# A change to a kernel

A Trainium2 kernel in raw Bass. Each change is traced through the code before it is run; then its result is given, and at the end why.

## The inputs

The reference program's inputs, by name, type and shape:

~~~text
x: float32 [32, 64, 128]
ctx_768: float32 [32, 64, 96]
L0_attn_key_param_tokens: float32 [512, 128]
L0_attn_value_param_tokens: float32 [512, 128]
L0_xattn_Wq: float32 [128, 1024]
L0_xattn_Wk: float32 [96, 1024]
L0_xattn_Wv: float32 [96, 1024]
L0_xattn_Wo: float32 [1024, 128]
L0_xattn_bo: float32 [128]
L0_ffn_W1: float32 [8, 128, 512]
L0_ffn_b1: float32 [8, 512]
L0_ffn_W2: float32 [8, 512, 128]
L0_ffn_b2: float32 [8, 128]
L0_ffn_Wr: float32 [128, 8]
L0_ffn_br: float32 [8]
~~~

## The kernel

This version passes the check below. Parts that the changes do not touch are left out, as marked.

~~~python
import math
from contextlib import ExitStack
import concourse.bass as bass
from concourse import mybir
ALU = mybir.AluOpType
ACT = mybir.ActivationFunctionType
F32 = mybir.dt.float32
F32R = mybir.dt.float32r
BF16 = mybir.dt.bfloat16
I32 = mybir.dt.int32
U32 = mybir.dt.uint32
AX = mybir.AxisListType
P = 128
EPS = 1e-5
def build_program(nc, x, ctx, key, value, wq, wk, wv, wo, bo, w1, b1, w2, b2, wr, br, out):
    B, L, D = x.shape
    C = ctx.shape[2]
    S = key.shape[0]
    INNER = wq.shape[1]
    DH = 64
    H = INNER // DH
    HP = H // 2
    E, _, F = w1.shape
    T = B * L
    NT = T // P
    SC = S // P
    FC = F // P
    NB = T // 512
    CB = T // 256
    assert D == P and L == DH and H * DH == INNER and T % 512 == 0
    U = 6
    TILES = NT + E - 1
    ROUNDS = -(-TILES // U)
    LAST = TILES - U * (ROUNDS - 1)
    REGION = T + P
    SPARE = TILES - NT
    PADS = 3
    ROW = D + 4
    GATE, TOKEN = D, D + 1
    EW = F + FC + D
    SCALE = 1.0 / 8.0
# ... lines 42 to 44 left out
    routed = nc.dram_tensor("routed_rows", [E * REGION + SPARE * P, ROW], F32).ap()
    es = ExitStack()
    with es:
        def sb(name, shape, dt=F32):
            return es.enter_context(nc.sbuf_tensor(name, shape, dt))
        def pb(name, shape):
            return es.enter_context(nc.psum_tensor(name, shape, F32))
        def sem(name):
            return es.enter_context(nc.semaphore(name))
# ... lines 54 to 75 left out
        a_hi = sb("a_hi", [C, 2, HP, D], F32R)
        a_lo = sb("a_lo", [C, 2, HP, D], F32R)
# ... lines 78 to 92 left out
        kp_all = sb("kp_all", [P, 2, H, 256])
# ... lines 94 to 135 left out
        place = sb("place", [P, E])
# ... lines 137 to 154 left out
        def part(*shape):
            size = math.prod(shape)
            at, taken[0] = taken[0], taken[0] + size
            assert taken[0] <= 2 * H * 256
            flat = kf[:, at:at + size]
            if len(shape) == 1:
                return flat
            if len(shape) == 2:
                return flat.rearrange("p (a n) -> p a n", n=shape[1])
            return flat.rearrange("p (a c n) -> p a c n", c=shape[1], n=shape[2])
        xs = part(U, ROW)
        token = part(U, 1)
# ... lines 167 to 178 left out
        b4 = pb("b4", [P, 512])
# ... lines 180 to 182 left out
        bank = [b01[:, 0:512], b01[:, 512:1024], b23[:, 0:512], b23[:, 512:1024],
                b4[:, :], b5[:, :], b6[:, :], b7[:, :]]
        o2_bank, lg_bank, rank_bank = bank[7][:, 256:384], bank[7][:, 384:392], bank[7][:, 400:408]
        kz_bank = (bank[4], bank[5], bank[6])
        sc_bank = (bank[2], bank[3], bank[0])
        s_ps = b01[:, :].rearrange("p (h k) -> p h k", k=L)
# ... lines 189 to 203 left out
        b1t_ps, b1t_ok = sem("b1t_ps"), sem("b1t_ok")
        ctxt_ps, ctxt_ok, ctxt_hi_ok, ctxt_lo_ok = sem("ctxt_ps"), sem("ctxt_ok"), sem("ctxt_hi_ok"), sem("ctxt_lo_ok")
        kz_ps, kz_ok, z_ok = sem("kz_ps"), sem("kz_ok"), sem("z_ok")
        x1t_ok, s_ready, max_ok, sub_ok, exp_ok, sum_ok, pinv_ok, pn_ok = (
            sem("x1t_ok"), sem("s_ready"), sem("max_ok"), sem("sub_ok"), sem("exp_ok"), sem("sum_ok"),
# ... lines 209 to 227 left out
        CONSTS = 12
        def wait(eng, s, n):
            if not isinstance(n, int) or n > 0:
                eng.wait_ge(s, n)
        def waits_apart(eng, *waits):
            counts = [n if isinstance(n, int) else eng.to_reg(n) for _, n in waits]
            eng.wait_ge(const_ok, 1)
            for (s, _), n in zip(waits, counts):
                wait(eng, s, n)
        def tiles(eng, slot):
            for u in range(U):
                slot(0, u)
            with eng.Fori(1, ROUNDS - 1) as i:
                for u in range(U):
                    slot(i, u)
            for u in range(LAST):
                slot(ROUNDS - 1, u)
        def group(block, s, at):
            g = 4 + 8 * (s % 2) + at
            return block + 1 + g // 16, (s // 2 + 1 + g // 16) % 2, g % 16
        def groups_made(last, s):
            return 8 if not last or s == 0 else (4 if s == 1 else 0)
        def kz_of(g):
            return kz_bank[(g + 4) % 8 % 3]
        def z_copy(copy, n, q, g, b, h2, *how):
            pair, four = (g - 8) // 4, (g - 8) % 4
            src = kz_of(g)[L * b:L * (b + 1), 256 * h2:256 * (h2 + 1)].rearrange("p (c d) -> p c d", d=D)
            return copy(z_all[L * h2:L * (h2 + 1), q, pair, b, 2 * four:2 * four + 2, :], src, *how)
        def z_done(block, g):
            return 4 * (block + g // 16) + max(0, (g % 16 - 8) // 2 + 1)
        def ahead(i, u, n):
            if isinstance(i, int) and U * i + u + n >= TILES:
                return None
            return i + (u + n) // U, (u + n) % U
        def back(i, u, n):
            return (i, u - n) if u >= n else (i - 1, u - n + U)
        block = es.enter_context(nc.Block())
        @block.sync
        def _(sp):
            sp.dma_start(key_in[:, :, :], key.rearrange("(c p) d -> p c d", p=P)).then_inc(key_in_ok, 16)
# ... lines 268 to 290 left out
            def ctx_load(n, slot):
                sp.wait_ge(ctxt_ps, n - 1)
                sp.dma_start(ctx_in[:, slot, :, :],
                             cf[bass.ds(n * 256, 256), :].rearrange("(c p) d -> p c d", p=P)
                             ).then_inc(ctx_in_ok[slot], 16)
            with sp.Fori(0, (CB - 2) // 2) as i:
                ctx_load(2 * i + 2, 0)
                ctx_load(2 * i + 3, 1)
            sp.wait_ge(pad_at_ok, 1)
            for e in range(E):
                at = sp.value_load(pad_at[0:1, e:e + 1], min_val=e * REGION, max_val=e * REGION + T + P - PADS * P)
                sp.dma_start(routed[bass.ds(at, PADS * P), :].rearrange("(c p) r -> p c r", p=P), pad_row[:, :, :]
                             ).then_inc(pad_ok, 16)
            sp.wait_ge(table_ok, 1)
            sp.wait_ge(spare_ok, 16 * SPARE)
            for n in range(2):
                sp.wait_ge(scat_ok[n], 16 * (NT // 2))
            def tile_load(i, u):
                wait(sp, token_ok, U * i + u - U + 1)
                at = sp.value_load(row_of[0:1, bass.ds(U * i + u, 1)], min_val=0,
                                   max_val=E * REGION + (SPARE - 1) * P)
                sp.dma_start(xs[:, u, :], routed[bass.ds(at, P), :]).then_inc(xs_ok[u], 16)
            tiles(sp, tile_load)
            for u in range(U):
                sp.wait_ge(out_ok[u], 16 * (ROUNDS if u < LAST else ROUNDS - 1))
        @block.gpsimd
        def _(pl):
            g = nc.gpsimd
# ... lines 319 to 329 left out
            g.iota(pad_row[:, :, TOKEN].bitcast(I32), [[0, PADS]], base=2 * T, channel_multiplier=0
                   ).then_inc(const_ok, 1)
            g.iota(token_no[:, :], [[P, NT]], base=0, channel_multiplier=1).then_inc(const_ok, 1)
            g.iota(expert_no[:, :], [[1, E]], base=0, channel_multiplier=0,
                   allow_small_or_imprecise_dtypes=True).then_inc(const_ok, 1)
# ... lines 335 to 349 left out
            def norm_inverses(n):
                pl.wait_ge(ssv_ok, n + 1)
                wait(pl, r1_ok, n)
                g.tensor_tensor(inv[:, :], ssv[:, :], minus_half[:, :], ALU.pow).then_inc(inv_ok, 1)
            def scales1(n):
                pl.wait_ge(mv1_ok, n + 1)
                g.tensor_tensor(ve1[:, :], mv1[:, :, 1], eps[:, :], ALU.add).then_inc(ve1_ok, 1)
                pl.wait_ge(ve1_ok, n + 1)
                wait(pl, x1_ok, n)
                g.tensor_tensor(rs1[:, :], ve1[:, :], minus_half[:, :], ALU.pow).then_inc(rs1_ok, 1)
            def add_bias(n):
                pl.wait_ge(x1_ok, n + 1)
                g.tensor_tensor(x1b_all[:, 4 * n:4 * n + 4, :], x1[:, n % 2, :, :],
                                bo_all[:, :].unsqueeze(1).broadcast_to([P, 4, D]), ALU.add).then_inc(x1b_ok, 1)
# ... lines 364 to 369 left out
            def x1t_copy(p, s):
                wait(pl, s_ready, p - 1)
                src = x1t_all[:, P * p:P * (p + 1)] if isinstance(p, int) else x1t_all[:, bass.ds(p * P, P)]
                g.tensor_copy(x1t[:, s % 2, :], src).then_inc(x1t_ok, 1)
            def rstd(p):
                pl.wait_ge(mv2_ok, p + 1)
                g.tensor_tensor(ve2[:, :], mv2[:, 1:2], eps[:, 0:1], ALU.add).then_inc(ve2_ok, 1)
                pl.wait_ge(ve2_ok, p + 1)
                g.tensor_tensor(rs2[:, :], ve2[:, :], minus_half[:, 0:1], ALU.pow).then_inc(rs2_ok, 1)
            def scatter(p, s):
                if isinstance(p, int) and p == NT - 2:
                    pl.wait_ge(pad_ok, 16 * E)
                waits_apart(pl, (row_ok, p + 1), (pos_ok, p + 1))
                g.indirect_dma_start(out=routed,
                                     out_offset=bass.IndirectOffsetOnAxis(ap=posi[:, s % 2:s % 2 + 1].bitcast(U32), axis=0),
                                     in_=row[:, s % 2, :], in_offset=None, bounds_check=last_routed,
                                     oob_is_err=False).then_inc(scat_ok[s % 2], 16)
            def slot(p, s, last=False):
                if not (isinstance(p, int) and p == 0):
                    scatter(p - 1, s - 1)
                rstd(p)
                if not (last and s >= 2):
                    x1t_copy(p + 2, s)
# ... lines 393 to 403 left out
            def scatter_out(i, u):
                waits_apart(pl, (o3_ok, U * i + u + 1))
                g.indirect_dma_start(out=of,
                                     out_offset=bass.IndirectOffsetOnAxis(ap=token[:, u, :].bitcast(U32), axis=0),
                                     in_=ot[:, u, :], in_offset=None, bounds_check=last_token,
                                     oob_is_err=False).then_inc(out_ok[u], 16)
            def slot(i, u):
                if not (isinstance(i, int) and U * i + u < 2):
                    scatter_out(*back(i, u, 2))
                pl.wait_ge(mv3_ok, U * i + u + 1)
                g.tensor_tensor(ve3[:, u % 3, :], mv3[:, u % 3, 1:2], eps[:, 0:1], ALU.add).then_inc(ve3_ok, 1)
                pl.wait_ge(ve3_ok, U * i + u + 1)
                g.tensor_tensor(rs3[:, u % 3, :], ve3[:, u % 3, :], minus_half[:, 0:1], ALU.pow).then_inc(rs3_ok, 1)
            tiles(pl, slot)
            scatter_out(ROUNDS - 1, LAST - 2)
            scatter_out(ROUNDS - 1, LAST - 1)
        @block.tensor
        def _(pe):
            mm = nc.tensor.matmul
# ... lines 423 to 427 left out
            def x_transposes(n):
                pe.wait_ge(x_in_ok[n], 16)
                wait(pe, x_lo_ok, n)
                for c in range(4):
                    t = nc.tensor.transpose(bank[1][:, P * c:P * (c + 1)], x_in[:, n, c, :], ident[:, :])
                t.then_inc(xt_ps, 1)
# ... lines 434 to 449 left out
            def square_sums(n):
                pe.wait_ge(sqsum_ok, 3 * (n + 1))
                wait(pe, ssv_ok, n)
                for t in range(4):
                    m = mm(bank[6][:, t:t + 1], ss_sb[:, n % 2, P * t:P * (t + 1)], ones[:, :], start=True, stop=True)
                m.then_inc(ss_ps, 1)
# ... lines 456 to 465 left out
            def x1_transposes(n):
                pe.wait_ge(x1_ok, n + 1)
                wait(pe, x1t_all_ok, n)
                for c in range(4):
                    t = nc.tensor.transpose(bank[7][:, P * c:P * (c + 1)], x1[:, n % 2, c, :], ident[:, :])
                t.then_inc(x1t_ps, 1)
# ... lines 472 to 484 left out
            for i in range(6):
# ... lines 486 to 493 left out
                for c in range(4):
                    at = (4 * (i % 2) + c) * P
                    t = nc.tensor.transpose(bank[i % 2][:, P * c:P * c + rows], w[:, at:at + P], ident[0:rows, 0:rows])
                t.then_inc(wt_ps, 1)
            def products(what, i):
                half, h2 = i // 2, i % 2
                o = bank[2 + i]
                if what:
                    pe.wait_ge(a_lo_ok, i + 1)
                elif i < 2:
                    pe.wait_ge(gelu_ok, SC * NB)
                else:
                    pe.wait_ge(r1_ok, NB)
                for c in range(4):
                    hp = 4 * half + c
                    rows = slice(DH * h2, DH * (h2 + 1))
                    left = (wkt, wvt)[what][rows, hp, :]
                    right = (wqt, wo_in)[what][rows, hp, :]
                    m = mm(o[0:C, P * c:P * (c + 1)], left, right, start=True, stop=True)
                m.then_inc(ab_ps, 1)
            def ctx_transposes(n, slot, p=None):
                pe.wait_ge(ctx_in_ok[slot], 8 * (n - slot) + 16)
                wait(pe, ctxt_ok, n)
                if p is None:
                    pe.wait_ge(x1t_all_ok, NB - 1)
                else:
                    pe.wait_ge(r2_ok, p + 1)
                for c in range(2):
                    t = nc.tensor.transpose(bank[7][0:C, P * c:P * (c + 1)], ctx_in[:, slot, c, :], ident[:, :])
                t.then_inc(ctxt_ps, 1)
            def kz_free(n, g):
                at = (g + 4) % 8
                was = g - (3 if at >= 3 else (2, 2, 5)[at])
                if isinstance(n, int) and 16 * n + was < 0:
                    return
                wait(pe, kz_ok, 16 * n + was + 1)
                if was % 16 >= 8 and was % 2 == 0:
                    wait(pe, z_ok, z_done(n, was))
            def keys_values(n, q, g):
                if g == 0:
                    pe.wait_ge(ctxt_lo_ok, n + 1)
                kz_free(n, g)
                o = kz_of(g)
                if g < 8:
                    for c in range(2):
                        ah, al = a_hi[:, c, g, :], a_lo[:, c, g, :]
                        half = o[:, 256 * c:256 * (c + 1)]
                        mm(half, ah, ctxt_hi[:, q, :], start=True, stop=False)
                        mm(half, ah, ctxt_lo[:, q, :], start=False, stop=False)
                        m = mm(half, al, ctxt_hi[:, q, :], start=False, stop=True)
                else:
                    pair, four = (g - 8) // 4, (g - 8) % 4
                    hi, lo = ctxt_hi[:, q, P * pair:P * (pair + 1)], ctxt_lo[:, q, P * pair:P * (pair + 1)]
                    bh, bl = b_hi[:, :, 2 * four:2 * four + 2, :], b_lo[:, :, 2 * four:2 * four + 2, :]
                    o = o.rearrange("p (a c d) -> p a c d", a=2, c=2)
                    mm(o, hi, bh, start=True, stop=False)
                    mm(o, hi, bl, start=False, stop=False)
                    m = mm(o, lo, bh, start=False, stop=True)
                m.then_inc(kz_ps, 1)
            def cross_scores(p, s):
                q, j = s // 2 % 2, s % 2
                pe.wait_ge(x1t_ok, p + 1)
                wait(pe, sub_ok, p)
                pe.wait_ge(kz_ok, 8 * (p - j) + 8)
                for half in range(2):
                    for b in range(2):
                        at = P * j + L * b
                        m = mm(bank[half][L * b:L * (b + 1), :].rearrange("q (h k) -> q h k", k=L),
                               x1t[:, s % 2, L * b:L * (b + 1)], kp_all[:, q, 8 * half:8 * half + 8, at:at + L],
                               start=True, stop=True)
                m.then_inc(s_ready, 1)
            def prob_transposes(p):
                pe.wait_ge(pn_ok, p + 1)
                wait(pe, pt_ok, p)
                for c in range(HP):
                    t = nc.tensor.transpose(pt_ps[:, c, :], pn_sb[:, 2 * c:2 * c + 2, :].rearrange("p a k -> p (a k)"),
                                            ident[:, :])
                t.then_inc(pt_ready, 1)
            def attend(p, s):
                q, j = s // 2 % 2, s % 2
                pe.wait_ge(pt_ok, p + 1)
                wait(pe, place_ok, p)
                pe.wait_ge(kz_ok, 8 * p + 12 - 4 * j)
                pe.wait_ge(z_ok, 2 * p + 2)
                for c in range(HP):
                    for b in range(2):
                        m = mm(o2_bank[L * b:L * (b + 1), :], pt_sb[:, c, L * b:L * (b + 1)],
                               z_all[:, q, j, b, c, :], start=(c == 0), stop=(c == HP - 1))
                m.then_inc(o2_ps, 1)
            def x2_transpose(p, j, has_ctx):
                pe.wait_ge(x2_ok, p + 1)
                if isinstance(p, int) and p == NT - 2:
                    pe.wait_ge(pad_at_ok, 1)
                if has_ctx is not None:
                    pe.wait_ge(ctxt_ok, has_ctx + 1)
                nc.tensor.transpose(bank[7][:, 0:P], row[:, j, 0:D], ident[:, :]).then_inc(x2t_ps, 1)
            def router_logits(p):
                pe.wait_ge(x2t_ok, p + 1)
                mm(lg_bank, x2t[:, :], wr_sb[:, :], start=True, stop=True).then_inc(lg_ps, 1)
            def ranks(p):
                pe.wait_ge(oh_ok, p + 1)
                wait(pe, seen_up, p)
                o = rank_bank
                mm(o, before_b[:, :], oh_b[:, :], start=True, stop=False)
                mm(o, ones_b[:, :], seen_b[:, :], start=False, stop=True).then_inc(rank_ps, 1)
            def expert_counts(pairs):
                pe.wait_ge(seen_up, pairs)
                if pairs < NT:
                    pe.wait_ge(r2_ok, pairs + 1)
                mm(rank_bank, ones_b[:, :], seen_b[:, :], start=True, stop=True).then_inc(count_ps, 1)
            def slot(p, s, last=False):
                j = s % 2
                def kz(*places):
                    for at in places:
                        if at < groups_made(last, s):
                            keys_values(*group(blk(p), s, at))
                prob_transposes(p)
                if not (isinstance(p, int) and p == 0):
                    ranks(p - 1)
                if not (last and s == 3):
                    cross_scores(p + 1, s + 1)
                kz(0, 1)
                attend(p, s)
                if last and s == 2:
                    expert_counts(NT - 2)
                kz(2)
                has_ctx = j == 0 and not last
                if has_ctx:
                    ctx_transposes(blk(p) + 2, (s // 2) % 2, p)
                kz(3, 4, 5)
                x2_transpose(p, j, blk(p) + 2 if has_ctx else None)
                kz(6)
                router_logits(p)
                kz(7)
            def blk(p):
                return p // 2 if isinstance(p, int) else blk_of[0]
            blk_of = [None]
            pe.wait_ge(wt_ok, 4)
# ... lines 632 to 638 left out
            ctx_transposes(1, 1)
            products(1, 2)
            products(1, 3)
            pe.wait_ge(small_in_ok, 64)
            nc.tensor.transpose(bank[0][:, 0:E * FC], b1_in[:, :], ident[0:E * FC, 0:E * FC]).then_inc(b1t_ps, 1)
            pe.wait_ge(ctxt_ok, 2)
            x1_transposes(NB - 1)
            pe.wait_ge(b_lo_ok, 4)
            pe.wait_ge(ssv_ok, NB)
            for g in range(9):
                keys_values(0, 0, g)
            cross_scores(0, 0)
            for g in range(9, 16):
                keys_values(0, 0, g)
            for g in range(4):
                keys_values(1, 1, g)
            for s in range(4):
                slot(s, s)
            with pe.Fori(1, NT // 4 - 1) as i:
                for s in range(4):
                    blk_of[0] = 2 * i + s // 2
                    slot(4 * i + s, s)
            for s in range(4):
                slot(NT - 4 + s, s, last=True)
            ranks(NT - 1)
            expert_counts(NT)
            def transpose_rows(i, u):
                pe.wait_ge(xs_ok[u], 16 * (i + 1))
                nc.tensor.transpose(bank[u % 2][:, 0:P], xs[:, u, 0:D], ident[:, :]).then_inc(xst_ps, 1)
            def hidden(i, u):
                t = U * i + u
                pe.wait_ge(ew_ok, t + 1)
                pe.wait_ge(xst_ok, t + 1)
                for c in range(FC):
                    m = mm(bank[2 + u % 2][:, P * c:P * (c + 1)], ew[:, u, P * c:P * (c + 1)], xst[:, u % 2, :],
                           start=True, stop=True)
                m.then_inc(h_ps, 1)
            def project(i, u, e):
                t = U * i + u
                pe.wait_ge(h_ok, FC * (t + 1))
                wait(pe, yb_ok, t - 1)
                for c in range(FC):
                    m = mm(bank[4 + u % 2][:, 0:D], ht[:, u % 2, c, :], w2_all[:, bass.ds(e, 1), c, :],
                           start=(c == 0), stop=(c == FC - 1))
                m.then_inc(y_ps, 1)
            def slot(i, u):
                e = pe.value_load(expert_of[0:1, bass.ds(U * i + u, 1)], min_val=0, max_val=E - 1)
                if ahead(i, u, 2):
                    transpose_rows(*ahead(i, u, 2))
                if ahead(i, u, 1):
                    hidden(*ahead(i, u, 1))
                project(i, u, e)
# ... lines 691 to 695 left out
            tiles(pe, slot)
        @block.scalar
        def _(act):
            a = nc.scalar.activation
            def split_x(n):
                act.wait_ge(xt_ps, n + 1)
                wait(act, sc_ps, SC * n)
                a(x_hi, bank[1], ACT.Copy).then_inc(x_hi_ok, 1)
            def gelu(n, c):
                i = SC * n + c
                act.wait_ge(sc_ps, i + 1)
                if c == 0:
                    wait(act, o1_ps, n - 1)
                a(g_sb[:, n % 2, c, :], sc_bank[i % 3], ACT.Gelu).then_inc(gelu_ok, 1)
            def square(n, c):
                act.wait_ge(gelu_ok, SC * n + c + 1)
                wait(act, sqsum_ok, 3 * n)
                a(sq_sb[:, c, :], g_sb[:, n % 2, c, :], ACT.Square).then_inc(sq_ok, 1)
            def x1t_copy(n):
                act.wait_ge(x1t_ps, n + 1)
                a(x1t_all[:, 512 * n:512 * (n + 1)], bank[7], ACT.Copy).then_inc(x1t_all_ok, 1)
            act.wait_ge(seen_ok, 5)
            a(table_in[:, :], eps[:, 0:1], ACT.Gelu)
            split_x(0)
# ... lines 720 to 730 left out
            for i in range(6):
                act.wait_ge(wt_ps, i + 1)
                dst, rows = ((wqt, P), (wkt, C), (wvt, C))[i // 2]
                a(dst[:, 4 * (i % 2):4 * (i % 2) + 4, :],
                  bank[i % 2].rearrange("p (c n) -> p c n", n=P)[:, :, 0:rows], ACT.Copy).then_inc(wt_ok, 1)
                if i == 3:
                    x1t_copy(NB - 2)
            def ab_copy(i):
                act.wait_ge(ab_ps, i + 1)
                half, h2 = i // 2 % 2, i % 2
                src = bank[2 + i % 4][0:C, :].rearrange("c (a d) -> c a d", d=D)
                if i < 4:
                    a(a_hi[:, h2, 4 * half:4 * half + 4, :], src, ACT.Copy).then_inc(a_hi_ok, 1)
                else:
                    a(b_hi[:, h2, 4 * half:4 * half + 4, :], src, ACT.Copy).then_inc(b_ok, 1)
            def ctx_copy(n, slot):
                act.wait_ge(ctxt_ps, n + 1)
                a(ctxt[:, slot, :], bank[7][0:C, 0:256], ACT.Copy).then_inc(ctxt_ok, 1)
            for i in range(4):
                ab_copy(i)
            a(table_in[:, :], eps[:, 0:1], ACT.Exp)
            ctx_copy(0, 0)
            ab_copy(4)
            ab_copy(5)
            ctx_copy(1, 1)
            ab_copy(6)
            ab_copy(7)
            act.wait_ge(b1t_ps, 1)
            a(ew_all[:, :, F:F + FC], bank[0][:, 0:E * FC].rearrange("p (e c) -> p e c", c=FC), ACT.Copy
              ).then_inc(b1t_ok, 1)
            x1t_copy(NB - 1)
            def kz_copy(n, q, g):
                act.wait_ge(kz_ps, 16 * n + g + 1)
                src = kz_of(g)
                if g < 8:
                    m = a(kp_all[:, q, 2 * g:2 * g + 2, :], src.rearrange("p (c t) -> p c t", t=256), ACT.Copy)
                else:
                    for b in range(1 - g % 2, 2):
                        for h2 in range(2):
                            m = z_copy(a, n, q, g, b, h2, ACT.Copy)
                m.then_inc(kz_ok, 1)
            def exps(p):
                act.wait_ge(sub_ok, p + 1)
                wait(act, pn_ok, p)
                a(pe_sb[:, :, :], ps_sb[:, :, :], ACT.Exp, scale=SCALE).then_inc(exp_ok, 1)
            def gate_exp(p):
                act.wait_ge(ld_ok, p + 1)
                wait(act, row_ok, p)
                a(lexp[:, :], ld[:, :], ACT.Exp, accum_out=lsum[:, :]).then_inc(lsum_ok, 1)
            def prob_copy(p):
                act.wait_ge(pt_ready, p + 1)
                a(pt_sb[:, :, :], pt_ps, ACT.Copy).then_inc(pt_ok, 1)
            def x2t_copy(p):
                act.wait_ge(x2t_ps, p + 1)
                a(x2t[:, :], bank[7][:, 0:P], ACT.Copy).then_inc(x2t_ok, 1)
            def slot(p, s, n, last=False):
                def kz(*places):
                    for at in places:
                        if at < groups_made(last, s):
                            kz_copy(*group(n, s, at))
                prob_copy(p)
                kz(0)
                if not (isinstance(p, int) and p == 0):
                    gate_exp(p - 1)
                kz(1)
                if not (last and s == 3):
                    exps(p + 1)
                kz(2)
                if s % 2 == 0 and not last:
                    ctx_copy(n + 2, (s // 2) % 2)
                kz(3, 4, 5)
                x2t_copy(p)
                kz(6, 7)
            for g in range(16):
                if g == 12:
                    exps(0)
                kz_copy(0, 0, g)
            for g in range(4):
                kz_copy(1, 1, g)
            for s in range(4):
                slot(s, s, s // 2)
            with act.Fori(1, NT // 4 - 1) as i:
                for s in range(4):
                    slot(4 * i + s, s, 2 * i + s // 2)
            for s in range(4):
                slot(NT - 4 + s, s, (NT - 4 + s) // 2, last=True)
            gate_exp(NT - 1)
            def transposed_copy(i, u):
                t = U * i + u
                act.wait_ge(xst_ps, t + 1)
                wait(act, h_ps, t - 1)
                a(xst[:, u % 2, :], bank[u % 2][:, 0:P], ACT.Copy).then_inc(xst_ok, 1)
            def gelus(i, u):
                t = U * i + u
                act.wait_ge(h_ps, t + 1)
                wait(act, y_ps, t - 1)
                for c in range(FC):
                    a(ht[:, u % 2, c, :], bank[2 + u % 2][:, P * c:P * (c + 1)], ACT.Gelu,
                      bias=ew[:, u, F + c:F + c + 1]).then_inc(h_ok, 1)
            def slot(i, u):
                if ahead(i, u, 2):
                    transposed_copy(*ahead(i, u, 2))
                if ahead(i, u, 1):
                    gelus(*ahead(i, u, 1))
# ... lines 835 to 837 left out
            gelus(0, 0)
            tiles(act, slot)
        @block.vector
        def _(dve):
            v = nc.vector
# ... lines 843 to 846 left out
            def split_x(n):
                dve.wait_ge(x_hi_ok, n + 1)
                wait(dve, sc_ps, SC * n)
                v.tensor_tensor(x_lo, bank[1], x_hi.bitcast(F32), ALU.subtract).then_inc(x_lo_ok, 1)
            def mean_squares(n):
                dve.wait_ge(ss_ps, n + 1)
                wait(dve, inv_ok, n)
                v.tensor_scalar(ssv[:, :], bank[6][:, 0:4], 1.0 / S, None, ALU.mult).then_inc(ssv_ok, 1)
# ... lines 855 to 871 left out
            def norm1(n):
                dve.wait_ge(rs1_ok, n + 1)
                wait(dve, x1t_ps, n - 1)
                wait(dve, x1b_ok, n - 1)
                for t in range(4):
                    m = v.tensor_scalar(x1[:, n % 2, t, :], r1[:, t, :], mv1[:, t, 0:1], rs1[:, t:t + 1],
                                        ALU.subtract, ALU.mult)
                m.then_inc(x1_ok, 1)
            def add_squares(n, step):
                if step < 2:
                    dve.wait_ge(sq_ok, SC * n + 2 * step + 2)
                    v.tensor_tensor(sq2[:, step, :], sq_sb[:, 2 * step, :], sq_sb[:, 2 * step + 1, :], ALU.add
                                    ).then_inc(sqsum_ok, 1)
                else:
                    dve.wait_ge(sqsum_ok, 3 * n + 2)
                    wait(dve, ss_ps, n - 1)
                    v.tensor_tensor(ss_sb[:, n % 2, :], sq2[:, 0, :], sq2[:, 1, :], ALU.add).then_inc(sqsum_ok, 1)
# ... lines 889 to 905 left out
            norm1(NB - 1)
            for i in range(4):
                dve.wait_ge(a_hi_ok, i + 1)
                half, h2 = i // 2, i % 2
                v.tensor_tensor(a_lo[:, h2, 4 * half:4 * half + 4, :],
                                bank[2 + i][0:C, :].rearrange("c (a d) -> c a d", d=D),
                                a_hi[:, h2, 4 * half:4 * half + 4, :].bitcast(F32), ALU.subtract).then_inc(a_lo_ok, 1)
            def split_ctx(n, slot):
                dve.wait_ge(ctxt_ok, n + 1)
                wait(dve, kz_ps, 16 * (n - 1))
                v.tensor_copy(ctxt_hi[:, slot, :], ctxt[:, slot, :]).then_inc(ctxt_hi_ok, 1)
                dve.wait_ge(ctxt_hi_ok, n + 1)
                v.tensor_tensor(ctxt_lo[:, slot, :], ctxt[:, slot, :], ctxt_hi[:, slot, :].bitcast(F32), ALU.subtract
                                ).then_inc(ctxt_lo_ok, 1)
            for i in range(4):
                if i % 2 == 0:
                    split_ctx(i // 2, i // 2)
                dve.wait_ge(b_ok, i + 1)
                half, h2 = i // 2, i % 2
                v.tensor_tensor(b_lo[:, h2, 4 * half:4 * half + 4, :],
                                bank[2 + i][0:C, :].rearrange("c (a d) -> c a d", d=D),
                                b_hi[:, h2, 4 * half:4 * half + 4, :].bitcast(F32), ALU.subtract).then_inc(b_lo_ok, 1)
            def z_part(n, q, g):
                dve.wait_ge(kz_ps, 16 * n + g + 1)
                z_copy(v.tensor_copy, n, q, g, 0, 0)
                z_copy(v.tensor_copy, n, q, g, 0, 1).then_inc(z_ok, 1)
            def heads(t):
                return t[:, :].unsqueeze(2).broadcast_to([P, H, L])
            def maxes(p):
                dve.wait_ge(s_ready, p + 1)
                v.reduce_max(smax[:, :], s_ps, AX.X).then_inc(max_ok, 1)
            def subtract_max(p):
                dve.wait_ge(max_ok, p + 1)
                wait(dve, exp_ok, p)
                v.tensor_tensor(ps_sb[:, :, :], s_ps, heads(smax), ALU.subtract).then_inc(sub_ok, 1)
            def sums(p):
                dve.wait_ge(exp_ok, p + 1)
                v.reduce_sum(psum_l[:, :], pe_sb[:, :, :], AX.X).then_inc(sum_ok, 1)
            def normalise(p):
                dve.wait_ge(sum_ok, p + 1)
                v.reciprocal(pinv[:, :], psum_l[:, :]).then_inc(pinv_ok, 1)
                dve.wait_ge(pinv_ok, p + 1)
                wait(dve, pt_ready, p)
                v.tensor_tensor(pn_sb[:, :, :], pe_sb[:, :, :], heads(pinv), ALU.mult).then_inc(pn_ok, 1)
            def at(tensor, p):
                return tensor[:, p, :] if isinstance(p, int) else tensor[:, bass.ds(p, 1), :]
            def stats2(p):
                dve.wait_ge(o2_ps, p + 1)
                v.tensor_tensor(r2[:, :], o2_bank, at(x1b_all, p), ALU.add).then_inc(r2_ok, 1)
                dve.wait_ge(r2_ok, p + 1)
                v.bn_stats(st2[:, :], r2[:, :]).then_inc(st2_ok, 1)
                waits_apart(dve, (x2_ok, p), (st2_ok, p + 1))
                v.bn_aggr(mv2[:, :], st2[:, :]).then_inc(mv2_ok, 1)
            def norm2(p, s):
                dve.wait_ge(rs2_ok, p + 1)
                if not (isinstance(p, int) and p < 2):
                    dve.wait_ge(scat_ok[s % 2], 8 * (p - s % 2))
                v.tensor_scalar(row[:, s % 2, 0:D], r2[:, :], mv2[:, 0:1], rs2[:, :], ALU.subtract, ALU.mult
                                ).then_inc(x2_ok, 1)
            def choose(p):
                dve.wait_ge(lg_ps, p + 1)
                v.tensor_tensor(lg[:, :], lg_bank, br_all[:, :], ALU.add).then_inc(lg_ok, 1)
                waits_apart(dve, (lg_ok, p + 1))
                v.max(lmax[:, :], lg[:, :]).then_inc(lmax_ok, 1)
                waits_apart(dve, (lmax_ok, p + 1))
                v.max_index(lidx[:, :], lmax[:, :], lg[:, :]).then_inc(lidx_ok, 1)
                v.tensor_scalar(ld[:, :], lg[:, :], lmax[:, 0:1], None, ALU.subtract).then_inc(ld_ok, 1)
                dve.wait_ge(lidx_ok, p + 1)
                v.tensor_copy(lidf[:, :], lidx[:, 0:1]).then_inc(lidf_ok, 1)
                dve.wait_ge(lidf_ok, p + 1)
                wait(dve, rank_ps, p)
                v.tensor_scalar(oh_b[:, :], expert_no[:, :], lidf[:, :], None, ALU.is_equal).then_inc(oh_ok, 1)
            def read_ranks(p):
                dve.wait_ge(rank_ps, p + 1)
                v.tensor_tensor(place[:, :], rank_bank, region_base[:, :], ALU.add).then_inc(place_ok, 1)
                v.tensor_tensor(seen_b[:, :], seen_b[:, :], oh_b[:, :], ALU.add).then_inc(seen_up, 1)
            def finish_row(p, s):
                dve.wait_ge(place_ok, p + 1)
                v.tensor_tensor(placed[:, :], place[:, :], oh_b[:, :], ALU.mult).then_inc(placed_ok, 1)
                dve.wait_ge(lsum_ok, p + 1)
                v.reciprocal(row[:, s % 2, GATE:GATE + 1], lsum[:, :])
                src = token_no[:, p:p + 1] if isinstance(p, int) else token_no[:, bass.ds(p, 1)]
                v.tensor_copy(row[:, s % 2, TOKEN:TOKEN + 1].bitcast(I32), src).then_inc(row_ok, 1)
                dve.wait_ge(placed_ok, p + 1)
                v.reduce_sum(posf[:, :], placed[:, :], AX.X).then_inc(placed2, 1)
                dve.wait_ge(placed2, p + 1)
                v.tensor_copy(posi[:, s % 2:s % 2 + 1], posf[:, :]).then_inc(pos_ok, 1)
            def slot(p, s, n, last=False):
                more = not (last and s == 3)
                first = isinstance(p, int) and p == 0
                def z_at(at):
                    if (at >= 4) == (s % 2 == 0) and at < groups_made(last, s):
                        z_part(*group(n, s, at))
                if not first:
                    read_ranks(p - 1)
                if more:
                    maxes(p + 1)
                    subtract_max(p + 1)
                z_at(0)
                if not first:
                    finish_row(p - 1, (s - 1) % 2)
                stats2(p)
                if last and s == 2:
                    dve.wait_ge(count_ps, 1)
                    v.tensor_tensor(pad_at[:, :], rank_bank[0:1, :], region_base[0:1, :], ALU.add
                                    ).then_inc(pad_at_ok, 1)
                if more:
                    sums(p + 1)
                z_at(2)
                norm2(p, s)
                if more:
                    normalise(p + 1)
                z_at(4)
                if s % 2 == 0 and not last:
                    split_ctx(n + 2, (s // 2) % 2)
                z_at(6)
                choose(p)
            maxes(0)
            z_part(0, 0, 8)
            subtract_max(0)
            z_part(0, 0, 10)
            sums(0)
            z_part(0, 0, 12)
            normalise(0)
            z_part(0, 0, 14)
            for s in range(4):
                slot(s, s, s // 2)
            with dve.Fori(1, NT // 4 - 1) as i:
                for s in range(4):
                    slot(4 * i + s, s, 2 * i + s // 2)
            for s in range(4):
                slot(NT - 4 + s, s, (NT - 4 + s) // 2, last=True)
            read_ranks(NT - 1)
            finish_row(NT - 1, 1)
            steps = [0]
            def step(ins):
                steps[0] += 1
                ins.then_inc(tab, 1)
                dve.wait_ge(tab, steps[0])
# ... lines 1045 to 1066 left out
            def expert_load(i, u):
                return dve.value_load(expert_of[0:1, bass.ds(U * i + u, 1)], min_val=0, max_val=E - 1)
            def expert_copy(i, u, e):
                wait(dve, h_ok, FC * (U * i + u - U + 1))
                v.tensor_copy(ew[:, u, :], ew_all[:, bass.ds(e, 1), :]).then_inc(ew_ok, 1)
            def scales3(i, u):
                waits_apart(dve, (st3_ok, U * i + u + 1))
                v.bn_aggr(mv3[:, u % 3, :], st3[:, u % 3, :]).then_inc(mv3_ok, 1)
            def norm3(i, u):
                dve.wait_ge(rs3_ok, U * i + u + 1)
                v.tensor_scalar(ot[:, u, :], r3[:, u % 3, :], mv3[:, u % 3, 0:1], rs3[:, u % 3, :],
                                ALU.subtract, ALU.mult).then_inc(o3_ok, 1)
            def slot(i, u):
                t, b = U * i + u, u % 2
                after = ahead(i, u, 4)
                if after:
                    e = expert_load(*after)
                dve.wait_ge(y_ps, t + 1)
                v.tensor_tensor(yb[:, b, :], bank[4 + b][:, 0:D], ew[:, u, F + FC:EW], ALU.add).then_inc(yb_ok, 1)
                if not (isinstance(i, int) and t < 1):
                    scales3(*back(i, u, 1))
                if after:
                    expert_copy(*after, e)
                dve.wait_ge(yb_ok, t + 1)
                v.scalar_tensor_tensor(r3[:, u % 3, :], yb[:, b, :], xs[:, u, GATE:GATE + 1], xs[:, u, 0:D],
                                       ALU.mult, ALU.add).then_inc(r3_ok, 1)
                if not (isinstance(i, int) and i == 0):
                    dve.wait_ge(out_ok[u], 16 * i)
                v.tensor_copy(token[:, u, :], xs[:, u, TOKEN:TOKEN + 1]).then_inc(token_ok, 1)
                if not (isinstance(i, int) and t < 2):
                    norm3(*back(i, u, 2))
                dve.wait_ge(r3_ok, t + 1)
                v.bn_stats(st3[:, u % 3, :], r3[:, u % 3, :]).then_inc(st3_ok, 1)
# ... lines 1100 to 1105 left out
_INS = ["x", "ctx_768", "L0_attn_key_param_tokens", "L0_attn_value_param_tokens", "L0_xattn_Wq", "L0_xattn_Wk",
        "L0_xattn_Wv", "L0_xattn_Wo", "L0_xattn_bo", "L0_ffn_W1", "L0_ffn_b1", "L0_ffn_W2", "L0_ffn_b2",
        "L0_ffn_Wr", "L0_ffn_br"]
def kernel(**inputs):
# ... lines 1110 to 1115 left out
    for name in _INS:
        a = np.ascontiguousarray(inputs[name])
        arrays[f"in_{name}"] = a
        args.append(nc.dram_tensor(f"in_{name}", a.shape, mb.dt.from_np(a.dtype), kind="ExternalInput").ap())
    args.append(nc.dram_tensor("out", (32, 64, 128), mb.dt.float32, kind="ExternalOutput").ap())
    build_program(nc, *args)
    r = run_bass_kernel_spmd(nc, [arrays], core_ids=[0])
    return r.results[0]["out"]
~~~

## The check

Each version is built for the chip and then run in the instruction-level simulator with its race detector on. The run must end, and the outputs must be finite and agree with the reference within bounds. A version can fail by a data race, a semaphore race, a deadlock, NaN or inf, wrong values, a read of memory that it has not written, or a refusal by the build. The simulator fills memory that was never written with NaN and refuses most reads of bytes that still belong to an earlier tile.

## Change 1, to the kernel above

~~~diff
--- before.py
+++ after.py
@@ -242,19 +242,27 @@
                     slot(i, u)
             for u in range(LAST):
                 slot(ROUNDS - 1, u)
-        def group(block, s, at):
-            g = 4 + 8 * (s % 2) + at
-            return block + 1 + g // 16, (s // 2 + 1 + g // 16) % 2, g % 16
-        def groups_made(last, s):
-            return 8 if not last or s == 0 else (4 if s == 1 else 0)
-        def kz_of(g):
-            return kz_bank[(g + 4) % 8 % 3]
-        def z_copy(copy, n, q, g, b, h2, *how):
-            pair, four = (g - 8) // 4, (g - 8) % 4
-            src = kz_of(g)[L * b:L * (b + 1), 256 * h2:256 * (h2 + 1)].rearrange("p (c d) -> p c d", d=D)
+        KEYS, VALUES = "keys", "values"
+        opening = ([(0, KEYS, i) for i in range(8)] + [(0, VALUES, 0), (0, VALUES, 1)] +
+                   [(1, KEYS, 0), (0, VALUES, 2), (1, KEYS, 1), (0, VALUES, 3), (0, VALUES, 4)] +
+                   [(1, KEYS, 2), (0, VALUES, 5), (1, KEYS, 3), (0, VALUES, 6), (0, VALUES, 7)])
+        OPEN = len(opening)
+        even = [g for i in range(4) for g in ((1, KEYS, 4 + i), (1, VALUES, i))]
+        odd = [g for i in range(4) for g in ((1, VALUES, 4 + i), (2, KEYS, i))]
+        def shared(g):
+            return g[1] == VALUES and g[2] % 2 == 0
+        SHARED = sum(map(shared, opening))
+        def kz_of(at):
+            return kz_bank[at % 3]
+        def opening_place(n):
+            return (n - OPEN) % 8
+        def places(s, last):
+            groups = (even, odd)[s % 2]
+            return [(at, g) for at, g in enumerate(groups) if not last or s == 0 or (s == 1 and g[0] == 1)]
+        def z_copy(copy, at, q, g, b, h2, *how):
+            pair, four = g[2] // 4, g[2] % 4
+            src = kz_of(at)[L * b:L * (b + 1), 256 * h2:256 * (h2 + 1)].rearrange("p (c d) -> p c d", d=D)
             return copy(z_all[L * h2:L * (h2 + 1), q, pair, b, 2 * four:2 * four + 2, :], src, *how)
-        def z_done(block, g):
-            return 4 * (block + g // 16) + max(0, (g % 16 - 8) // 2 + 1)
         def ahead(i, u, n):
             if isinstance(i, int) and U * i + u + n >= TILES:
                 return None
@@ -521,28 +529,19 @@
                 for c in range(2):
                     t = nc.tensor.transpose(bank[7][0:C, P * c:P * (c + 1)], ctx_in[:, slot, c, :], ident[:, :])
                 t.then_inc(ctxt_ps, 1)
-            def kz_free(n, g):
-                at = (g + 4) % 8
-                was = g - (3 if at >= 3 else (2, 2, 5)[at])
-                if isinstance(n, int) and 16 * n + was < 0:
-                    return
-                wait(pe, kz_ok, 16 * n + was + 1)
-                if was % 16 >= 8 and was % 2 == 0:
-                    wait(pe, z_ok, z_done(n, was))
-            def keys_values(n, q, g):
-                if g == 0:
-                    pe.wait_ge(ctxt_lo_ok, n + 1)
-                kz_free(n, g)
-                o = kz_of(g)
-                if g < 8:
+            def group(at, block, q, g):
+                o = kz_of(at)
+                if g[1] == KEYS:
+                    if g[2] == 0:
+                        pe.wait_ge(ctxt_lo_ok, block + 1)
                     for c in range(2):
-                        ah, al = a_hi[:, c, g, :], a_lo[:, c, g, :]
+                        ah, al = a_hi[:, c, g[2], :], a_lo[:, c, g[2], :]
                         half = o[:, 256 * c:256 * (c + 1)]
                         mm(half, ah, ctxt_hi[:, q, :], start=True, stop=False)
                         mm(half, ah, ctxt_lo[:, q, :], start=False, stop=False)
                         m = mm(half, al, ctxt_hi[:, q, :], start=False, stop=True)
                 else:
-                    pair, four = (g - 8) // 4, (g - 8) % 4
+                    pair, four = g[2] // 4, g[2] % 4
                     hi, lo = ctxt_hi[:, q, P * pair:P * (pair + 1)], ctxt_lo[:, q, P * pair:P * (pair + 1)]
                     bh, bl = b_hi[:, :, 2 * four:2 * four + 2, :], b_lo[:, :, 2 * four:2 * four + 2, :]
                     o = o.rearrange("p (a c d) -> p a c d", a=2, c=2)
@@ -550,11 +549,28 @@
                     mm(o, hi, bl, start=False, stop=False)
                     m = mm(o, lo, bh, start=False, stop=True)
                 m.then_inc(kz_ps, 1)
+            def bank_before(at):
+                return 3 if at >= 3 else (2, 2, 5)[at]
+            def slot_group(p, s, at, g):
+                was = at - bank_before(at)
+                wait(pe, kz_ok, OPEN + 8 * p + was + 1)
+                slots = (even, odd)[(s + 1) % 2] + (even, odd)[s % 2]
+                if shared(slots[8 + was]):
+                    wait(pe, z_ok, SHARED + 2 * p - 2 + sum(map(shared, slots[:8 + was + 1])))
+                group(at, blk(p) + g[0], (s // 2 + g[0]) % 2, g)
+            def opening_group(n):
+                at, g = opening_place(n), opening[n]
+                was = n - bank_before(at)
+                if was >= 0:
+                    wait(pe, kz_ok, was + 1)
+                    if shared(opening[was]):
+                        wait(pe, z_ok, sum(map(shared, opening[:was + 1])))
+                group(at, g[0], g[0], g)
             def cross_scores(p, s):
                 q, j = s // 2 % 2, s % 2
                 pe.wait_ge(x1t_ok, p + 1)
                 wait(pe, sub_ok, p)
-                pe.wait_ge(kz_ok, 8 * (p - j) + 8)
+                pe.wait_ge(kz_ok, 8 if isinstance(p, int) and p == 0 else OPEN + 8 * (p - j - 2) + 7)
                 for half in range(2):
                     for b in range(2):
                         at = P * j + L * b
@@ -573,7 +589,10 @@
                 q, j = s // 2 % 2, s % 2
                 pe.wait_ge(pt_ok, p + 1)
                 wait(pe, place_ok, p)
-                pe.wait_ge(kz_ok, 8 * p + 12 - 4 * j)
+                if isinstance(p, int) and p < 2:
+                    pe.wait_ge(kz_ok, OPEN)
+                else:
+                    pe.wait_ge(kz_ok, OPEN + 8 * (p - 1) - 1 if j else OPEN + 8 * (p - 1))
                 pe.wait_ge(z_ok, 2 * p + 2)
                 for c in range(HP):
                     for b in range(2):
@@ -603,15 +622,15 @@
                 mm(rank_bank, ones_b[:, :], seen_b[:, :], start=True, stop=True).then_inc(count_ps, 1)
             def slot(p, s, last=False):
                 j = s % 2
-                def kz(*places):
-                    for at in places:
-                        if at < groups_made(last, s):
-                            keys_values(*group(blk(p), s, at))
+                def kz(*at):
+                    for place, g in places(s, last):
+                        if place in at:
+                            slot_group(p, s, place, g)
                 prob_transposes(p)
+                if not (last and s == 3):
+                    cross_scores(p + 1, s + 1)
                 if not (isinstance(p, int) and p == 0):
                     ranks(p - 1)
-                if not (last and s == 3):
-                    cross_scores(p + 1, s + 1)
                 kz(0, 1)
                 attend(p, s)
                 if last and s == 2:
@@ -645,13 +664,11 @@
             x1_transposes(NB - 1)
             pe.wait_ge(b_lo_ok, 4)
             pe.wait_ge(ssv_ok, NB)
-            for g in range(9):
-                keys_values(0, 0, g)
+            for n in range(9):
+                opening_group(n)
             cross_scores(0, 0)
-            for g in range(9, 16):
-                keys_values(0, 0, g)
-            for g in range(4):
-                keys_values(1, 1, g)
+            for n in range(9, OPEN):
+                opening_group(n)
             for s in range(4):
                 slot(s, s)
             with pe.Fori(1, NT // 4 - 1) as i:
@@ -759,15 +776,15 @@
             a(ew_all[:, :, F:F + FC], bank[0][:, 0:E * FC].rearrange("p (e c) -> p e c", c=FC), ACT.Copy
               ).then_inc(b1t_ok, 1)
             x1t_copy(NB - 1)
-            def kz_copy(n, q, g):
-                act.wait_ge(kz_ps, 16 * n + g + 1)
-                src = kz_of(g)
-                if g < 8:
-                    m = a(kp_all[:, q, 2 * g:2 * g + 2, :], src.rearrange("p (c t) -> p c t", t=256), ACT.Copy)
+            def kz_copy(n, at, q, g):
+                act.wait_ge(kz_ps, n + 1)
+                if g[1] == KEYS:
+                    m = a(kp_all[:, q, 2 * g[2]:2 * g[2] + 2, :], kz_of(at).rearrange("p (c t) -> p c t", t=256),
+                          ACT.Copy)
                 else:
-                    for b in range(1 - g % 2, 2):
+                    for b in ((1,) if shared(g) else (0, 1)):
                         for h2 in range(2):
-                            m = z_copy(a, n, q, g, b, h2, ACT.Copy)
+                            m = z_copy(a, at, q, g, b, h2, ACT.Copy)
                 m.then_inc(kz_ok, 1)
             def exps(p):
                 act.wait_ge(sub_ok, p + 1)
@@ -784,10 +801,10 @@
                 act.wait_ge(x2t_ps, p + 1)
                 a(x2t[:, :], bank[7][:, 0:P], ACT.Copy).then_inc(x2t_ok, 1)
             def slot(p, s, n, last=False):
-                def kz(*places):
-                    for at in places:
-                        if at < groups_made(last, s):
-                            kz_copy(*group(n, s, at))
+                def kz(*at):
+                    for place, g in places(s, last):
+                        if place in at:
+                            kz_copy(OPEN + 8 * p + place, place, (s // 2 + g[0]) % 2, g)
                 prob_copy(p)
                 kz(0)
                 if not (isinstance(p, int) and p == 0):
@@ -801,12 +818,10 @@
                 kz(3, 4, 5)
                 x2t_copy(p)
                 kz(6, 7)
-            for g in range(16):
-                if g == 12:
+            for n, g in enumerate(opening):
+                if n == 13:
                     exps(0)
-                kz_copy(0, 0, g)
-            for g in range(4):
-                kz_copy(1, 1, g)
+                kz_copy(n, opening_place(n), g[0], g)
             for s in range(4):
                 slot(s, s, s // 2)
             with act.Fori(1, NT // 4 - 1) as i:
@@ -912,7 +927,8 @@
                                 a_hi[:, h2, 4 * half:4 * half + 4, :].bitcast(F32), ALU.subtract).then_inc(a_lo_ok, 1)
             def split_ctx(n, slot):
                 dve.wait_ge(ctxt_ok, n + 1)
-                wait(dve, kz_ps, 16 * (n - 1))
+                if not (isinstance(n, int) and n < 2):
+                    dve.wait_ge(kz_ps, OPEN + 8 * (2 * n - 5) + 7)
                 v.tensor_copy(ctxt_hi[:, slot, :], ctxt[:, slot, :]).then_inc(ctxt_hi_ok, 1)
                 dve.wait_ge(ctxt_hi_ok, n + 1)
                 v.tensor_tensor(ctxt_lo[:, slot, :], ctxt[:, slot, :], ctxt_hi[:, slot, :].bitcast(F32), ALU.subtract
@@ -925,10 +941,10 @@
                 v.tensor_tensor(b_lo[:, h2, 4 * half:4 * half + 4, :],
                                 bank[2 + i][0:C, :].rearrange("c (a d) -> c a d", d=D),
                                 b_hi[:, h2, 4 * half:4 * half + 4, :].bitcast(F32), ALU.subtract).then_inc(b_lo_ok, 1)
-            def z_part(n, q, g):
-                dve.wait_ge(kz_ps, 16 * n + g + 1)
-                z_copy(v.tensor_copy, n, q, g, 0, 0)
-                z_copy(v.tensor_copy, n, q, g, 0, 1).then_inc(z_ok, 1)
+            def z_part(n, at, q, g):
+                dve.wait_ge(kz_ps, n + 1)
+                z_copy(v.tensor_copy, at, q, g, 0, 0)
+                z_copy(v.tensor_copy, at, q, g, 0, 1).then_inc(z_ok, 1)
             def heads(t):
                 return t[:, :].unsqueeze(2).broadcast_to([P, H, L])
             def maxes(p):
@@ -993,13 +1009,16 @@
             def slot(p, s, n, last=False):
                 more = not (last and s == 3)
                 first = isinstance(p, int) and p == 0
-                def z_at(at):
-                    if (at >= 4) == (s % 2 == 0) and at < groups_made(last, s):
-                        z_part(*group(n, s, at))
+                def z_at(which):
+                    mine = [(at, g) for at, g in places(s, last) if shared(g)]
+                    if mine:
+                        at, g = mine[which]
+                        z_part(OPEN + 8 * p + at, at, (s // 2 + g[0]) % 2, g)
+                if more:
+                    maxes(p + 1)
                 if not first:
                     read_ranks(p - 1)
                 if more:
-                    maxes(p + 1)
                     subtract_max(p + 1)
                 z_at(0)
                 if not first:
@@ -1011,23 +1030,27 @@
                                     ).then_inc(pad_at_ok, 1)
                 if more:
                     sums(p + 1)
-                z_at(2)
                 norm2(p, s)
+                if s % 2 == 1:
+                    z_at(1)
                 if more:
                     normalise(p + 1)
-                z_at(4)
+                if s % 2 == 0:
+                    z_at(1)
                 if s % 2 == 0 and not last:
                     split_ctx(n + 2, (s // 2) % 2)
-                z_at(6)
                 choose(p)
+            mine = [n for n, g in enumerate(opening) if shared(g)]
+            def opening_part(i):
+                z_part(mine[i], opening_place(mine[i]), 0, opening[mine[i]])
+            opening_part(0)
             maxes(0)
-            z_part(0, 0, 8)
             subtract_max(0)
-            z_part(0, 0, 10)
+            opening_part(1)
             sums(0)
-            z_part(0, 0, 12)
+            opening_part(2)
             normalise(0)
-            z_part(0, 0, 14)
+            opening_part(3)
             for s in range(4):
                 slot(s, s, s // 2)
             with dve.Fori(1, NT // 4 - 1) as i:
~~~

### Trace

1. The hunks, in order.
 - Helpers: `group`, `groups_made`, `z_done` give way to `opening`, `even`, `odd`, `places`, `shared`. This touches kz banks 4, 5, 6 and the counts of `kz_ps`, `kz_ok`, `z_ok`.
 - PE: `kz_free` and `keys_values` become `group`, `slot_group`, `opening_group`. There are new thresholds in `cross_scores` and `attend`, and `cross_scores` moves ahead of `ranks`.
 - ACT: `kz_copy` takes a count and a place, and `exps(0)` moves to n == 13.
 - DVE: new `split_ctx` threshold, `z_part` by count, `maxes` ahead of `read_ranks`, z parts moved.

2. Tables by hand. `opening` has 20 entries: n=0..7 are keys 0..7 of block 0; 8 V0, 9 V1, 10 1K0, 11 V2, 12 1K1, 13 V3, 14 V4, 15 1K2, 16 V5, 17 1K3, 18 V6, 19 V7. So OPEN=20 and SHARED=4 (n=8, 11, 14, 18). `even` is K4 V0 K5 V1 K6 V2 K7 V3, shared at 1 and 5. `odd` is V4 2K0 V5 2K1 V6 2K2 V7 2K3, shared at 0 and 4. Bank by place: 4,5,6,4,5,6,4,5. `bank_before` gives 2, 2, 5, then 3, which matches this cycle.

3. Does the opening run? n=11 (place 7, bank 5) waits for n=8 and z_ok 1, given by `opening_part(0)` before `maxes(0)`. n=13 waits z_ok 2, after `subtract_max(0)`, whose scores are issued after n=8. n=17 (bank 6, was 14) waits z_ok 3, after `sums(0)`; that needs `exps(0)`, which ACT issues after copying n=12. n=18 needs only kz_ok 16. There is no cycle. Block 1 keys at n=10 wait `ctxt_lo_ok` 2, given by `split_ctx(1, 1)` earlier on DVE.

4. Thresholds for keys. `cross_scores(2)` waits 20+0+7=27, the count through K7 at place 6 of slot 0. For p=1 the value is 11, past the eight block 0 keys. A new block's K0 is copied at place 1 of an odd slot over the buffer that `cross_scores` of that same p read. Those matmuls were issued in the previous slot, and the Trainium skill states that MATMULs complete in program order, so the copy's `kz_ps` wait covers them.

5. Thresholds for values. `attend(2)` waits 28, through V3 at place 7 of slot 0. `attend(3)` waits 20+16-1=35, through V7 at place 6 of slot 1. z_ok 2p+2 is 6 and 8, matching 4+2 and 4+4. Slots 0 and 1 wait for kz_ok 20 and z_ok 2 and 4. These agree.

6. `split_ctx(2, 0)` waits kz_ps 20-8+7=19, while V7 of block 0 is n=19 and reaches count 20. Can the overwrite pass that read? `split_ctx` first waits `ctxt_ok` 3, whose copy waits `ctxt_ps` 3 from a transpose that PE issues in slot 0, after n=19. PE completion order closes it. In steady state V7 at place 6 gives exactly +7.

7. Bank reuse at the seam between opening and slot 0. `slot_group(0, 0, 0, K4)` has at=0 and was=-2. It waits kz_ok 20-2+1=19, so ACT has finished n=18. The bank is `kz_bank[0]`, bank 4, and n=18 had place (18-20)%8=6, also bank 4. n=18 is V6, a shared group: ACT copies b=1 and DVE copies b=0.
 The z wait is guarded by `shared(slots[8 + was])`. `slots` is `odd + even`, and slots[6] is odd[6] = (1, VALUES, 7), not shared. So no `z_ok` wait is emitted. The table describes a previous odd slot, but the real predecessor is the opening, whose last eight entries are in another order.

8. Does another wait order that DVE read before the K4 matmuls? The read is `opening_part(3)`, after `normalise(0)`. PE in slot 0: `prob_transposes(0)` waits pn_ok 1, raised by `normalise(0)`, before the z copies. `cross_scores(1, 1)` waits x1t_ok 2 (Pool work, whose printed wait is on `s_ready`), sub_ok 1 (earlier on DVE) and kz_ok 11. `ranks` is skipped at p=0. kz_ok 19 comes from ACT, whose chain includes `exps(0)` but no z copy. `attend(0)` waits z_ok 2 only, and comes after place 0.
 Nothing orders DVE's read of bank 4, partitions 0 to 63, against the K4 matmuls writing all 128 partitions. The Trainium skill calls a TensorE write beside a VectorE read on one bank and quadrant a collision. The other carried places close: at=1 follows n=19 (V7) and at=2 follows n=17 (K3), neither shared.

9. Middle slots. At odd p, place 0 follows even[6] (K7) and place 2 follows even[5] (V2), with a z wait. At even p≥2 place 0 follows odd[6] (V7), correctly unshared. Place 4 after place 1 and place 7 after place 4 wait z where shared. DVE issues those parts without depending on a later PE group.

10. The reorder. `cross_scores(p+1)` needs sub_ok p+1 from the previous slot, and `ranks(p-1)` needs `choose(p-1)`, also from the previous slot. DVE does `maxes` then `read_ranks` in the same order. `attend` waits place_ok p, which follows. No cycle.

11. The last four slots. out is (32, 64, 128), so T=2048 and NT=16. At p=13, s=1, `places` keeps 0, 2, 4, 6 with their original numbers, though only four groups are made. The base is 20+104=124. PE issues place 0 (kz_ps 125) and place 2 (126). ACT at place 2 waits kz_ps 124+2+1=127. PE at place 4 has was=1 and waits kz_ok 126, but kz_ok is 125 until ACT passes. Each waits on the other for ever. So a hang is also certain, if the run gets this far.

12. Weighing. Two faults stand. The missing `z_ok` edge at place 0 of slot 0 is unconditional: the pair is unordered on every schedule, and it is met before the dynamic loop. The hang at p=13 is certain too, but lies near the end of the main phase. A detector that follows ordering meets the bank 4 pair first, so the forecast is a data race. The hang is the alternative if the early pair goes unreported.

Verdict before the run: it fails with a data race (chance of passing: 2 in 100).

### Result

The version failed with a data race.

~~~text
PsumBankConflict: PSUM bank conflict (core 0): PE WRITE(b4) and the earlier DVE READ(b4) both use PSUM bank 4, partitions 0-31, and nothing orders them: the earlier instruction is DVE instruction #111 and engine PE is only synchronized with DVE instructions through #109.
Prior Instruction I-4373 : DVE TensorCopy out=[dt.float32@z_all_set+526848:[[8192, 64], [1, 256]]] in=[dt.float32@b4_set+256:[[512, 64], [1, 256]]]  update:S[z_ok]++1
Current Instruction I-1362 :  PE Matmult wait:S[kz_ok]>=19 out=[dt.float32@b4_set:[[512, 128], [1, 256]]] in=[dt.float32r@ctxt_hi_set+256:[[512, 96], [1, 256]], dt.float32r@a_hi_set+512:[[2048, 96], [1, 128]]] start_tensor_calc=True stop_tensor_calc=False tile_size=(128, 128) tile_position=(0, 0) 
~~~

## Trying a fix

Steps 7 and 8: `kz_ok>=19` guards I-1362, while `z_ok` from I-4373, DVE #111 on bank 4, goes unwaited. `slots` needs the opening's tail. Step 11's numbering also needs compacting; then `attend(15)`, wanting 131 of 128 copies, must want 128.

~~~diff
--- before.py
+++ after.py
@@ -259,5 +259,5 @@
         def places(s, last):
             groups = (even, odd)[s % 2]
-            return [(at, g) for at, g in enumerate(groups) if not last or s == 0 or (s == 1 and g[0] == 1)]
+            return list(enumerate(g for g in groups if not last or s == 0 or (s == 1 and g[0] == 1)))
         def z_copy(copy, at, q, g, b, h2, *how):
             pair, four = g[2] // 4, g[2] % 4
@@ -555,5 +555,6 @@
                 was = at - bank_before(at)
                 wait(pe, kz_ok, OPEN + 8 * p + was + 1)
-                slots = (even, odd)[(s + 1) % 2] + (even, odd)[s % 2]
+                before = opening[-8:] if isinstance(p, int) and p == 0 else (even, odd)[(s + 1) % 2]
+                slots = before + (even, odd)[s % 2]
                 if shared(slots[8 + was]):
                     wait(pe, z_ok, SHARED + 2 * p - 2 + sum(map(shared, slots[:8 + was + 1])))
@@ -592,4 +593,6 @@
                 if isinstance(p, int) and p < 2:
                     pe.wait_ge(kz_ok, OPEN)
+                elif isinstance(p, int) and p == NT - 1:
+                    pe.wait_ge(kz_ok, OPEN + 8 * (p - 2) + 4)
                 else:
                     pe.wait_ge(kz_ok, OPEN + 8 * (p - 1) - 1 if j else OPEN + 8 * (p - 1))
~~~

At place 0 of slot 0 the table now yields V6 and a wait for `z_ok` 4, which `opening_part(3)` raises without needing K4. At p=13 the values take places 0 to 3, so counts 125 to 128 match on PE, ACT and DVE, and `attend(15)` waits for 128. The bank cycle 4, 5, 6, 4 still fits `bank_before`. The remaining risk is a further fault hidden by the race; passing is likely. Chance of passing: 86 in 100.

The patched version passed the check.

The run confirms that the three edits together clear the reported race and that the run ends; the patched version was not run on a chip. No run tested the renumbering in `places` or the new `attend` count alone, so the need for them rests on the counts in the code, not on a run. The patch cures the fault: PE gives up starting slot 0's first group before DVE has copied values group 6. A `z_ok` wait for `SHARED` ahead of slot 0's first group, in place of the edit to `slots`, would order the same pair (not run).

## Why change 1 failed

The rule is the bank conflict. The PSUM page of the Trainium skill says that a TensorE write and a VectorE read overlapping on one bank and quadrant raise `PSUM_COLLISION` and that colliding reads mostly get wrong data, so a chip could go wrong too. The former kernel found the predecessor by group number in `kz_free`; at this place it was key group 2, which DVE does not read.

The trace in hindsight. The forecast was right. Step 7 decided it by comparing `slots[6]` with opening entry 18, and step 8 ruled out the other orderings. Its "no z copy" is too broad: opening entry 17 waits for `z_ok` 3, so `kz_ok` 19 does follow the first three opening parts, but not `opening_part(3)`.

Step 5 tested `attend` only for slots 0 to 3. At p = 15 it waits for 20 + 8 * 14 - 1 = 131, while 20 + 13 * 8 + 4 = 128 groups exist: a further hang that the trace missed (not run alone), so step 12's count of two faults is one short. Step 9 omits odd place 3 after shared place 0; `slot_group` does wait there.

Step 11's hang at p = 13 recounts correctly, though no run showed it. The patched version lacks it, since `places` numbers the four groups 0 to 3.

To carry over. When a buffer-reuse wait is chosen from a periodic table of predecessors, check the first trip against what the prologue really left in each bank, and the shortened last trips against the counts actually made.
